# A change to a kernel

A Trainium2 kernel in raw Bass. Each change is traced through the code before it is run; then its result is given, and at the end why.

## The inputs

The reference program's inputs, by name, type and shape:

~~~text
x: float32 [3125, 256]
src: int32 [50000]
dst: int32 [50000]
edge_attr_128: float32 [50000, 128]
edge_type_8: int32 [50000]
edge_weight: float32 [50000]
node_vec1: float32 [3125, 1]
node_vec1_n2: float32 [3125, 1]
L0_gnn_W1: float32 [256, 256]
L0_gnn_al1: float32 [4, 64]
L0_gnn_ar1: float32 [4, 64]
L0_gnn_W2: float32 [256, 256]
L0_gnn_al2: float32 [4, 64]
L0_gnn_ar2: float32 [4, 64]
L1_gnn_z_in: float32 [512, 256]
L1_gnn_z_out: float32 [512, 256]
L1_gnn_W_cent: float32 [1, 256]
L1_gnn_b_cent: float32 [256]
L1_gnn_W_vor: float32 [1, 256]
L1_gnn_b_vor: float32 [256]
L1_gnn_W_sum: float32 [128, 256]
L1_gnn_b_sum: float32 [256]
L2_gnn_weight: float32 [8, 8192]
L3_gnn_c1_w1: float32 [256, 256]
L3_gnn_c1_b1: float32 [256]
L3_gnn_c1_w2: float32 [256, 256]
L3_gnn_c1_b2: float32 [256]
L3_gnn_c1_g: float32 [256]
L3_gnn_c1_b: float32 [256]
L3_gnn_bn1_g: float32 [256]
L3_gnn_bn1_b: float32 [256]
L3_gnn_c2_w1: float32 [256, 256]
L3_gnn_c2_b1: float32 [256]
L3_gnn_c2_w2: float32 [256, 256]
L3_gnn_c2_b2: float32 [256]
L3_gnn_c2_g: float32 [256]
L3_gnn_c2_b: float32 [256]
L3_gnn_bn2_g: float32 [256]
L3_gnn_bn2_b: float32 [256]
~~~

## The kernel

This version passes the check below. Parts that the changes do not touch are left out, as marked.

~~~python
import math
from contextlib import ExitStack
import concourse.bass as bass
from concourse import mybir
ALU = mybir.AluOpType
ACT = mybir.ActivationFunctionType
AX = mybir.AxisListType
F32 = mybir.dt.float32
I32 = mybir.dt.int32
BF16 = mybir.dt.bfloat16
U8 = mybir.dt.uint8
P = 128
N = 3125
E = 50000
D = 256
HEADS = 4
HD = D // HEADS
KD = D // P
AD = 128
RELS = 8
NT = -(-N // P)
NP = NT * P
EC = -(-E // P) + 1
EP = EC * P
HC = EC // 2
PAIRS = EC // 2
T = PAIRS + NT - 1
UB = PAIRS // 2
RING = 28
RELEASE = 3
TURN = 20
NHOT = 5
LAG = 4
PAD_NODE = NP - 1
BIG = 1.0e30
# ... lines 36 to 47 stand in the diff
ARING = 64
ALOAD = 4
GROUP = 7
# ... lines 51 to 65 left out
        self.sem = sem
        self.at = 0
def gnn_program(nc, t, out):
# ... lines 69 to 71 left out
    def psum(name, shape, dt=F32, scope=None):
        return (scope or life).enter_context(nc.psum_tensor(name, shape, dt))
    phase_sems = []
    def sem(name):
        phase_sems.append(nc.alloc_semaphore(name))
        return phase_sems[-1]
    def lasting_sem(name):
        return life.enter_context(nc.semaphore(name))
# ... lines 80 to 92 left out
    acc = sb("acc", [P, NT, W_GAT])
# ... lines 94 to 96 left out
    ident = sb("ident", [P, P])
    before = sb("before", [P, P])
# ... lines 99 to 115 left out
    stats = sb("stats", [P, NT, 6])
    mv = sb("mv", [P, NT, 2])
    rstd = sb("rstd", [P, NT])
    shift = sb("shift", [P, NT])
    pair_landed = [Signal(lasting_sem(f"pair_landed{k}")) for k in range(RING)]
    class Steps:
        def __init__(self, tag, scope, gat, attr=None, signals=sem, by_row=()):
# ... lines 123 to 138 left out
            for u in range(PAIRS):
                at = pair_landed[u % RING]
                at.at += 16 * pool_chunks(u, gat, by_row)
                self.landed.append(at.at)
    def gather_pairs(pool, g, table, index, ring):
        for u in range(PAIRS):
            if u >= RING:
                pool.wait_ge(g.slot_free, u - RING + 1 + RELEASE)
            for j in range(pool_chunks(u, g.gat, g.by_row)):
                pool.indirect_dma_start(
# ... lines 149 to 154 stand in the diff
                      table.rearrange("n f -> (n f)").bitcast(U8)[bass.ds(row, ROW)].unsqueeze(0))           .then_inc(g.rows_landed[n % 2], 16)
    def sp_gather_rows(sp, tag, g, table, index, ring):
        for n, u in enumerate(g.by_row):
            if u >= RING:
                sp.wait_ge(g.slot_free, u - RING + 1 + RELEASE)
            if n >= 2:
                sp.wait_ge(g.rows_landed[n % 2], 16 * P * (n // 2))
            for q in range(0, SP_ROWS, ROW_REGS):
                w = min(ROW_REGS, SP_ROWS - q)
                at = [sp.alloc_register(f"{tag}_at{n}_{q + k}") for k in range(w)]
                sp.reg_load(at, index[n:n + 1, q:q + w])
                for k in range(w):
                    fetch_row(sp, g, n, q + k, at[k], table, ring)
# ... lines 168 to 174 stand in the diff
            act.wait_ge(g.step_done, done)
            act.sem_inc(g.slot_free, 1)
            act.wait_ge(pair_landed[u % RING].sem, g.landed[u])
# ... lines 178 to 180 left out
            act.sem_inc(g.pair_ready, 1)
            n, share = u // ROW_STEP, u % ROW_STEP
            if n < len(g.by_row):
                rest = P - SP_ROWS
                for k in range(rest * share // ROW_STEP, rest * (share + 1) // ROW_STEP):
                    p = SP_ROWS + k
                    if k % ROW_REGS == 0:
                        w = min(ROW_REGS, P - p)
                        at = [act.alloc_register(f"{tag}_at{n}_{p + x}") for x in range(w)]
                        act.reg_load(at, index[n:n + 1, p:p + w])
                    fetch_row(act, g, n, p, at[k % ROW_REGS], table, ring)
    def ready_pairs(act, tag, g, ring):
        lasts = [act.alloc_register(f"{tag}_last{k}") for k in range(RING)]
        done = act.alloc_register(f"{tag}_done")
        with act.Fori(0, PAIRS // RING) as i:
            act.reg_load(lasts, lastT[0:1, bass.ds(RING * i, RING)])
            for k in range(RING):
# ... lines 198 to 200 left out
                act.sem_inc(g.slot_free, 1)
                act.wait_ge(pair_landed[k].sem, 32 * i + g.landed[k])
                act.copy(ring[:, k, :, D:D + HEADS],
                         exC[:, bass.ds(u, 1), :, :].rearrange("p u j h -> p (u j) h"))
                for j in range(2):
                    for h in range(HEADS):
                        part_of_row = ring[:, k, j, h * HD:(h + 1) * HD]
                        last = act.activation(part_of_row, part_of_row, ACT.Copy,
                                              scale=exC[:, bass.ds(u, 1), j, h])
                last.then_inc(g.pair_ready, 1)
    def load_sorted_attr(sp, g, half, aring, between=None):
        rows = attr_d[half * HC * P:(half + 1) * HC * P, :].rearrange("(p c) f -> p c f", p=P)
        n = HC // ALOAD
        for q in range(n + 1):
            if q < n:
                if q >= ARING // ALOAD:
                    sp.wait_ge(g.attr_done, NHOT + ALOAD * (q + 1) - ARING + NT - 1)
                at = ALOAD * q % ARING
                sp.dma_start(aring[:, at:at + ALOAD, :], rows[:, ALOAD * q:ALOAD * (q + 1), :])\
                  .then_inc(g.attr_landed[q % 4], 16)
            if q:
                sp.wait_ge(g.attr_landed[(q - 1) % 4], 16 * ((q - 1) // 4 + 1))
                sp.sem_inc(g.attr_ready, ALOAD)
# ... lines 224 to 230 stand in the diff
        row = 32 * (2 + (g.attr or 0))
        rest = NT - 1
        def make_hot(s, k):
            dve.wait_ge(g.step_done, s + 1)
            if g.gat:
                last = dve.tensor_tensor(
                    hot[:, k % NHOT, :, :], lane[:, :].unsqueeze(1).to_broadcast([P, 2, P]),
# ... lines 238 to 245 left out
        def make_attr_hot(s, k, slot):
            dve.wait_ge(g.attr_done, s + 1)
            dve.wait_ge(g.attr_ready, s + 1)
            dve.tensor_scalar(hot_a[:, k % NHOT, :], lane[:, :],
                              aring[:, slot, AW - 1:AW],
                              minus_tile[:, g.attr, bass.ds(s, 1)], ALU.subtract, ALU.is_equal)\
               .then_inc(g.attr_hot_made, 1)
        def add_step(s, k, tile):
            dve.wait_ge(g.step_done, s + (NHOT + 1))
            dve.wait_ge(g.added, s + NHOT)
            dve.tensor_tensor(acc[:, tile, 0:g.width], acc[:, tile, 0:g.width],
                              ps[k % NHOT][:, 0:g.width], ALU.add).then_inc(g.added, 1)
        def add_attr(s, k, tile):
            dve.wait_ge(g.attr_done, s + (NHOT + 1))
            dve.wait_ge(g.attr_added, s + NHOT)
            dve.tensor_tensor(acc_a[:, tile, :], acc_a[:, tile, :], ps_a[k % NHOT][:, 0:AW - 1],
                              ALU.add).then_inc(g.attr_added, 1)
        def at_tile(q):
# ... lines 264 to 272 left out
        def turn(i, first=False):
            dve.reg_load(regs, tiles[row:row + 1, bass.ds(TURN * i, TURN)])
            for k in range(TURN):
                s = TURN * i + k
                if first and k == LAG and between is not None:
                    between()
                make_hot(s, k)
                if g.attr is not None:
                    make_attr_hot(s, k, at_attr_slot(k))
                if not first or k >= LAG:
# ... lines 283 to 297 stand in the diff
        row = 32 * (g.attr or 0)
        pe.sem_inc(g.step_done, NHOT)
        pe.sem_inc(g.added, NHOT)
# ... lines 301 to 307 stand in the diff
                if g.attr is not None:
                    pe.reg_alu(attr_slot, regs[k], 5, ALU.logical_shift_right)
                    pe.reg_alu(attr_slot, attr_slot, ARING - 1, ALU.bitwise_and)
                    slot = pe.snap(attr_slot, min_val=0, max_val=ARING - 1)
                    pe.wait_ge(g.attr_hot_made, s + 1)
                    pe.wait_ge(g.attr_added, s + 1)
                    pe.matmul(ps_a[k % NHOT][:, 0:AW - 1], hot_a[:, k % NHOT, :],
                              aring[:, slot, 0:AW - 1], start=True, stop=True).then_inc(g.attr_done, 1)
                pe.reg_alu(main_slot, regs[k], 31, ALU.bitwise_and)
                slot = pe.snap(main_slot, min_val=0, max_val=RING - 1)
                pe.reg_alu(pairs, regs[k], 11, ALU.logical_shift_right)
                pe.reg_alu(need, pairs, 1, ALU.max)
                pe.wait_ge(g.hot_made, s + 1)
                pe.wait_ge(g.added, s + 1)
                pe.wait_ge(g.pair_ready, need)
                for j in range(2):
# ... lines 324 to 329 stand in the diff
    masks = shared[:, 0:MASKS].bitcast(U8)
    mask = masks.rearrange("p (j n) -> p j n", j=EC)
    e = shared[:, MASKS:SHARED].rearrange("p (j h) -> p j h", j=EC)
    abuf = sb("abuf", [P, BUFS, GROUP, AW], scope=gat)
    reset_b = sb("reset_b", [P, EC], scope=gat)
    reset_e = sb("reset_e", [P, EC], scope=gat)
    attr_pos = sb("attr_pos", [P, EC], I32, gat)
    src_f = sb("src_f", [P, EC], scope=gat)
# ... lines 338 to 340 left out
    ends = sb("ends", [P, NT], scope=gat)
# ... lines 342 to 352 left out
    def carve(area, at, shape, dt=F32):
# ... lines 354 to 361 left out
    ring_flat = ring[:, :, :, :].rearrange("p r j f -> p (r j f)")
# ... lines 363 to 396 left out
    stage = carve(arena_flat, 0, (5, D))
# ... lines 398 to 408 left out
    rest = carve(arena_flat, 5490, (2 * HEADS * NT,))
    aring = carve(arena_flat, 0, (ARING, AW))
    hot = carve(arena_flat, ARING * AW, (NHOT, 2, P))
    hot_a = carve(arena_flat, ARING * AW + NHOT * 2 * P, (NHOT, P))
# ... lines 413 to 416 left out
    ps = banks + [wide[0][:, 0, :]]
    ps_a = [bank[:, W_GAT:W_GAT + AW - 1] for bank in ps]
# ... lines 419 to 427 left out
    s_consts, s_ready, s_src, s_srcf, s_ids, s_last_load, s_edge_rows, s_w, s_low = (
        sem(x) for x in ("constants_int", "constants_ready", "src_load", "src_floats", "ids_load", "last_load", "rows_load",
                         "projection_load", "lo_written"))
    s_x = [sem(f"x_load{k}") for k in range(5)]
    s_enc_zero, s_enc_in, s_enc, s_sig, s_term = (
        sem(x) for x in ("enc_zeroed", "enc_load", "encoded", "sigmoids", "terms_added"))
# ... lines 434 to 438 left out
        sem(x) for x in ("rank_total", "rank_prefix", "attr_places", "ints", "lo_turned", "lo_copied"))
    s_stats, s_root, s_scale, s_wx, s_row, s_turn, s_turned, s_proj, s_feat = (
        sem(x) for x in ("ln0_stats", "ln0_root", "ln0_scale", "projection_ready", "row_made", "row_turned",
                         "turn_copied", "projected", "feat_copied"))
# ... lines 443 to 445 left out
        sem(x) for x in ("rows_divided", "rows_negated", "rows_raised", "table_ready", "ones_column"))
    s_src_hot, s_dst_hot, s_abs, s_look, s_pick, s_sum = (
# ... lines 448 to 451 left out
        sem(x) for x in ("scores", "edge_columns", "carries", "columns_turned", "raised", "weights_written",
                         "weight_rows", "weights_turned"))
    s_sp, s_cmp, s_tiles, s_expand, s_expanded, s_rel, s_rt, s_acol, s_abound, s_acmp, s_atile = (
        sem(x) for x in ("last_spread", "steps_cmp", "steps_tile", "steps_expand", "steps_expanded", "steps_rel",
                         "steps_turned", "attr_columns", "attr_bounds", "attr_cmp", "attr_tiles"))
    steps = [Steps(f"ga{l}", gat, True, l) for l in range(2)]
    def wait_from(eng, signal, value):
        if value > 0:
            eng.wait_ge(signal, value)
# ... lines 461 to 468 left out
    def load_weights(sp, l):
        w, al, ar = weights[l]
        sp.dma_start(wx[l][:, :, 0:D], w.rearrange("(c p) m -> p c m", p=P)).then_inc(s_w, 16)
# ... lines 472 to 492 left out
        load_sorted_attr(sp, steps[l], l, aring, between=(lambda q: load_terms(sp, q)) if l else None)
    def pool_scatter(pool, l):
        pool.wait_ge(s_pos, l + 1)
        for g in range(GROUPS * l, GROUPS * (l + 1)):
            at = GROUP * g
# ... lines 498 to 503 left out
    def rank_half(dve, h):
        at = h * HC
# ... lines 506 to 690 left out
    def pe_project(pe, l):
        pe.wait_ge(s_wx, l + 1)
        for n in range(NT + 1):
            if n < NT:
                pe.wait_ge(s_row, NT * l + n + 1)
                wait_from(pe, s_turned, NT * l + n - 1)
                for c in range(KD):
                    last = pe.transpose(banks[n % 2][:, c * P:(c + 1) * P], hrow[:, n % 3, c * P:(c + 1) * P],
                                        ident[:, :])
                last.then_inc(s_turn, 1)
            if l == 0 and n == 14:
                rank_prefix(pe, 1)
            if n >= 1:
                k = n - 1
                pe.wait_ge(s_turned, NT * l + k + 1)
                wait_from(pe, s_feat, NT * l + k - 1)
                for c in range(KD):
                    last = pe.matmul(banks[2 + k % 2][:, 0:DX], turned[:, k % 2, c * P:(c + 1) * P],
                                     wx[l][:, c, :], start=(c == 0), stop=(c == KD - 1))
                last.then_inc(s_proj, 1)
    def copy_turned(eng, copy, l, n):
        eng.wait_ge(s_turn, NT * l + n + 1)
        wait_from(eng, s_proj, NT * l + n - 1)
        copy(turned[:, n % 2, :], banks[n % 2][:, 0:D]).then_inc(s_turned, 1)
# ... lines 715 to 891 left out
        for way, (reset, source, target) in enumerate(((reset_b, e, m), (reset_e, m, v))):
# ... lines 893 to 941 left out
        for way in range(2):
# ... lines 943 to 1135 left out
    X = sb("X", [P, NT, D])
    HB = sb("HB", [P, NT, D])
    def middle():
        s_in = [sem(f"mid_load{c}") for c in range(6)]
        s_inx = [sem(f"mid_load_x{c}") for c in range(6)]
        s_w, s_b, s_zero, s_deg, s_blocks = (
            sem(x) for x in ("mid_weights", "mid_bias", "mid_zero", "mid_degrees", "mid_blocks"))
        s_zin = [sem(f"mid_z_in{k}") for k in range(6)]
        s_zout = [sem(f"mid_z_out{k}") for k in range(6)]
        s_att, s_neg, s_exp, s_norm, s_ln, s_root, s_shift, s_h, s_h2 = (
            sem(x) for x in ("mid_att", "mid_neg", "mid_exp", "mid_moments", "mid_logs", "mid_roots", "mid_shifts",
                             "mid_first", "mid_second"))
        s_at, s_atc, s_sum, s_u, s_ht, s_htc, s_rel = (
            sem(x) for x in ("mid_attr_turned", "mid_attr_copied", "mid_attr_projected", "mid_sum_taken",
                             "mid_turned", "mid_turn_copied", "mid_related"))
# ... lines 1151 to 1154 left out
        NST = 4
        with ExitStack() as scope:
# ... lines 1157 to 1172 left out
            stage = sb("mid_stage", [P, NST, RELS, D], scope=scope)
            p_attr = [psum(f"mid_p_attr{k}", [P, 512], scope=scope) for k in range(2)]
            p_turn = [psum(f"mid_p_turn{k}", [P, 512], scope=scope) for k in range(2)]
# ... lines 1176 to 1190 left out
            with nc.Block() as block:
# ... lines 1192 to 1278 left out
                def _(act):
# ... lines 1280 to 1289 left out
                    act.dma_start(wsum[:, :], t["L1_gnn_W_sum"]).then_inc(s_w, 16)
# ... lines 1291 to 1294 left out
                    for i in range(NT + 6):
                        if 15 <= i + 9 < NT:
                            copy_attr(i + 9)
                        if i < NT:
                            act.wait_ge(s_att, i + 1)
                            if i >= 3:
                                act.wait_ge(s_norm, i - 1)
                            act.activation(neg[:, i % 3, :], acc[:, i, 0:D], ACT.Relu, scale=-1.0)\
                               .then_inc(s_neg, 1)
                        if 2 <= i < NT + 4:
                            act.wait_ge(s_norm, i - 1)
# ... lines 1306 to 1311 left out
                        if 2 <= i < NT + 4:
                            act.wait_ge(s_ln, i - 1)
                            act.activation(root[:, i % 3, :], root[:, i % 3, :], ACT.Exp, scale=-0.5)\
                               .then_inc(s_root, 1)
# ... lines 1316 to 1321 left out
                        if 2 <= i < NT + 4:
                            act.wait_ge(s_shift, i - 1)
                        n = i - 2
                        if 0 <= n < NT:
                            act.activation(HB[:, n, :], X[:, n, :], ACT.Relu, bias=move[:, i % 3, 0:1],
                                           scale=root[:, i % 3, 0:1]).then_inc(s_h, 1)
                        n = i - 4
                        if 0 <= n < NT:
                            if n >= 3:
                                act.wait_ge(s_ht, n - 2)
                            act.activation(h2[:, n % 3, :], X[:, n, :], ACT.Relu, bias=move[:, i % 3, 1:2],
                                           scale=root[:, i % 3, 1:2]).then_inc(s_h2, 1)
# ... lines 1334 to 1340 left out
                def _(dve):
# ... lines 1342 to 1351 left out
                    def add_degrees(k):
                        dve.wait_ge(s_sum, k + 1)
# ... lines 1354 to 1358 left out
                    for i in range(NT + 6):
# ... lines 1360 to 1373 left out
                        if 2 <= i < NT + 4:
                            last.then_inc(s_norm, 1)
# ... lines 1376 to 1395 left out
                        if 0 <= n < NT:
                            dve.wait_ge(s_ht, n + 1)
                            if n >= 2:
                                dve.wait_ge(s_rel, 4 * (n - 1))
                            dve.tensor_copy(ht[:, n % 2, :], p_turn[n % 2][:, 0:D]).then_inc(s_htc, 1)
# ... lines 1401 to 1407 left out
                        if 2 <= i < NT + 4:
                            dve.wait_ge(s_root, i - 1)
                            dve.scalar_tensor_tensor(out=move[:, i % 3, :], in0=mom[:, i % 3, :, 0], scalar=-1.0,
                                                     in1=root[:, i % 3, :], op0=ALU.mult, op1=ALU.mult)\
                               .then_inc(s_shift, 1)
# ... lines 1413 to 1422 left out
    def tail():
        convs = ("c1", "c2")
        CH = [(4 * r, min(4 * r + 4, NT)) for r in range(-(-NT // 4))]
        NR = len(CH)
        WIDTHS = [min(N, b * P) - a * P for a, b in CH]
        ring = sb("t_ring", [P, RING, 2, D])
        used = [0]
        def small(*shape):
            at = used[0]
            used[0] += math.prod(shape)
            names = " ".join("abc"[:len(shape)])
# ... lines 1434 to 1441 stand in the diff
        b2 = sb("t_b2", [P, 2, KD])
        gb = sb("t_gb", [P, 2, 2, 2, KD])
        eps = sb("t_eps", [P, 2])
        ht = small(4, D)
        stage = small(5, D)
        tmp = sb("t_tmp", [P, 6, D])
# ... lines 1448 to 1460 stand in the diff
        row_rel = sb("t_row_rel", [len(BY_ROW), P], I32)
        g_rel = Steps("agr", life, False, by_row=BY_ROW)
        g_conv = [Steps(f"ag{tag}", life, False, by_row=BY_ROW) for tag in convs]
        s_rows, s_row_at = sem("t_row_edges"), sem("t_row_at")
# ... lines 1465 to 1472 stand in the diff
            for x in ("turned", "even_copied", "odd_copied", "convolved", "evicted", "coefs", "sqrt", "normed",
                      "normed_again"))
        s_back, s_sum, s_out, s_outp = (sem(x) for x in ("t_back", "t_out_sum", "t_out_ready", "t_out_ready_odd"))
        s_rect = sem("t_out_rectified")
        s_fin = [sem(f"t_out_stored{k}") for k in range(5)]
        def wait_from(eng, signal, value):
            if value > 0:
# ... lines 1480 to 1489 stand in the diff
            act.activation(stage[:, n % 5, :], stage[:, n % 5, :], ACT.Relu).then_inc(s_relu, 1)
# ... lines 1491 to 1648 stand in the diff
            dve_coefs(dve, z, 1)
        def act_odd(act, n):
            act.wait_ge(s_sum, n + 1)
            act.activation(tmp[:, n % 6, :], tmp[:, n % 6, :], ACT.Relu).then_inc(s_rect, 1)
        with nc.Block() as block:
            @block.sync
            def _(sp):
                chunk = ROW_STEP * 2 * P
# ... lines 1657 to 1661 left out
                for z, tag in enumerate(convs):
                    for w, goal in ((t[f"L3_gnn_{tag}_w1"], W1), (t[f"L3_gnn_{tag}_w2"], W2)):
                        sp.dma_start(goal[:, z, :, :], w.rearrange("(c p) m -> p c m", p=P)).then_inc(s_w, 16)
                    sp.dma_start(b1[:, z, :], t[f"L3_gnn_{tag}_b1"].unsqueeze(0).to_broadcast([P, D]))\
                      .then_inc(s_w, 16)
                    sp.dma_start(b2[:, z, :], t[f"L3_gnn_{tag}_b2"].rearrange("(c p) -> p c", p=P),
                                 allow_slow_non_contiguous=True).then_inc(s_w, 16)
                    for q, name in enumerate((f"L3_gnn_{tag}", f"L3_gnn_bn{z + 1}")):
                        for k, v in enumerate(("_g", "_b")):
                            sp.dma_start(gb[:, z, q, k, :], t[name + v].rearrange("(c p) -> p c", p=P),
                                         allow_slow_non_contiguous=True).then_inc(s_w, 16)
# ... lines 1673 to 1678 left out
                for k in range(4):
                    sp.wait_ge(s_out, 3 * k + 3)
                    sp.wait_ge(s_outp, 3 * k + 3)
                    sp.dma_start(rows[:, 6 * k:6 * k + 6, :], X[:, 6 * k:6 * k + 6, :]).then_inc(s_fin[k], 16)
                sp.wait_ge(s_out, (NT + 1) // 2)
                sp.dma_start(out[(NT - 1) * P:N, :], X[0:N - (NT - 1) * P, NT - 1, :]).then_inc(s_fin[4], 16)
                for k in range(5):
                    sp.wait_ge(s_fin[k], 16)
# ... lines 1687 to 1694 stand in the diff
                        pool.memset(acc[:, :, 0:D], 0.0).then_inc(s_zero, 1)
                    for k in range(5):
                        pool.wait_ge(stored[k], 16 * 5 * (z + 1))
                    gather_pairs(pool, g_conv[z], feat_d, srcC, ring)
                for n in range(1, NT, 2):
                    pool.wait_ge(s_rect, n // 2 + 1)
                    pool.tensor_tensor(X[:, n, :], X[:, n, :], tmp[:, n % 6, :], ALU.add).then_inc(s_outp, 1)
            @block.scalar
            def _(act):
# ... lines 1704 to 1710 stand in the diff
                    act_gather_rows(act, f"ag{tag}", g_conv[z], feat_d, row_src, ring)
                    act_convolve(act, z)
                    act_sqrt(act, z, 0)
                    for r in range(NR):
                        act_norm(act, z, 0, r, s_n1[z], ACT.Relu)
                    act_sqrt(act, z, 1)
                    for r in range(NR):
                        act_norm(act, z, 1, r, s_n2[z], ACT.Identity if z else ACT.Relu)
# ... lines 1719 to 1730 left out
            def _(dve):
                dve.memset(eps[:, 0:1], LN_EPS)
                dve.memset(eps[:, 1:2], BN_EPS).then_inc(s_eps, 1)
                dve.wait_ge(s_rows, 32)
                dve.scalar_tensor_tensor(out=row_rel[:, :], in0=row_src[:, :], scalar=float(RELS), in1=row_type[:, :],
                                         op0=ALU.mult, op1=ALU.add)
                dve.drain()
                dve.tensor_scalar(row_rel[:, :], row_rel[:, :], float(ROW), None, ALU.mult)
# ... lines 1739 to 1752 stand in the diff
                            dve_bias(dve, 1, n)
                for n in range(NT + 1):
# ... lines 1755 to 1761 stand in the diff
                        dve.scalar_tensor_tensor(out=X[:, k, :], in0=tmp[:, k % 6, :], scalar=0.0, in1=X[:, k, :],
# ... lines 1763 to 1785 stand in the diff
    life.close()
def kernel(**inputs):
# ... lines 1788 to 1818 left out
~~~

## The check

Each version is built for the chip and then run in the instruction-level simulator with its race detector on. The run must end, and the outputs must be finite and agree with the reference within bounds. A version can fail by a data race, a semaphore race, a deadlock, NaN or inf, wrong values, a read of memory that it has not written, or a refusal by the build. The simulator fills memory that was never written with NaN and refuses most reads of bytes that still belong to an earlier tile.

## Change 1, to the kernel above

~~~diff
--- before.py
+++ after.py
@@ -36,12 +36,14 @@
 LN_EPS = 1e-5
 BN_EPS = 1e-5
 ROW_STEP = 14
-BY_ROW = tuple(range(ROW_STEP, PAIRS - 1, ROW_STEP))
+NOTES = 172
+PEEL = 2
+SAFE = PAIRS
+BY_ROW = tuple(range(ROW_STEP, NOTES, ROW_STEP))
 SP_ROWS = 64
 ROW_REGS = 32
 ROW = 4 * D
 LASTS = 14
-LATE = 13
 W_GAT = D + HEADS + 1
 DX = D + 2 * HEADS
 AW = 130
@@ -149,6 +151,16 @@
                     out=ring[:, u % RING, j, 0:D], out_offset=None, in_=table,
                     in_offset=bass.IndirectOffsetOnAxis(ap=index[:, u, j:j + 1], axis=0),
                 ).then_inc(pair_landed[u % RING].sem, 16)
+            if not g.gat and u - 2 >= NOTES:
+                pool_note(pool, g, u - 2)
+        if not g.gat:
+            for u in range(PAIRS - 2, PAIRS):
+                pool_note(pool, g, u)
+    def pool_note(pool, g, u):
+        if u == NOTES:
+            pool.wait_ge(g.pair_ready, NOTES)
+        pool.wait_ge(pair_landed[u % RING].sem, g.landed[u])
+        pool.sem_inc(g.pair_ready, 1)
     def fetch_row(eng, g, n, p, at, table, ring):
         row = bass.RuntimeValue.of_register_unchecked(at, min_val=0, max_val=(table.shape[0] - 1) * ROW)
         eng.dma_start(ring[p:p + 1, g.by_row[n] % RING, 1, 0:D].bitcast(U8),
@@ -168,7 +180,7 @@
     def act_gather_rows(act, tag, g, table, index, ring):
         lasts = [act.alloc_register(f"{tag}_last{k}") for k in range(LASTS)]
         done = act.alloc_register(f"{tag}_done")
-        for u in range(PAIRS):
+        for u in range(NOTES):
             if u % LASTS == 0:
                 act.reg_load(lasts, lastT[0:1, u:u + LASTS])
             act.reg_alu(done, lasts[u % LASTS], 1, ALU.max)
@@ -224,7 +236,7 @@
             if between is not None:
                 between(q)
         sp.sem_inc(g.attr_ready, NT)
-    def add_steps(dve, tag, g, hot, ps, acc, hot_a=None, aring=None, ps_a=None, between=None):
+    def add_steps(dve, tag, g, hot, ps, acc, hot_a=None, aring=None, ps_a=None, between=None, late=None):
         regs = [dve.alloc_register(f"{tag}_tiles{k}") for k in range(TURN)]
         main_tile, attr_tile, attr_slot = (dve.alloc_register(f"{tag}_{x}")
                                            for x in ("tile", "attr_tile", "attr_slot"))
@@ -283,15 +295,22 @@
                     add_step(s - LAG, k + TURN - LAG, at_tile(k))
                     if g.attr is not None:
                         add_attr(s - LAG, k + TURN - LAG, at_attr_tile(k))
+                if late is not None and isinstance(i, int) and i:
+                    late(s)
         turn(0, first=True)
-        with dve.Fori(1, T // TURN) as i:
+        ends = T // TURN - (PEEL if late is not None else 0)
+        with dve.Fori(1, ends) as i:
+            turn(i)
+        for i in range(ends, T // TURN):
             turn(i)
         dve.reg_load(regs[0:LAG], tiles[row:row + 1, T:T + LAG])
         for k in range(LAG):
             add_step(T - LAG + k, T - LAG + k, at_tile(k))
             if g.attr is not None:
                 add_attr(T - LAG + k, T - LAG + k, at_attr_tile(k))
-    def multiply_steps(pe, tag, g, ring, hot, ps, hot_a=None, aring=None, ps_a=None):
+            if late is not None:
+                late(T + k)
+    def multiply_steps(pe, tag, g, ring, hot, ps, hot_a=None, aring=None, ps_a=None, late=None):
         regs = [pe.alloc_register(f"{tag}_slots{k}") for k in range(TURN)]
         main_slot, attr_slot, pairs, need = (pe.alloc_register(f"{tag}_{x}")
                                              for x in ("slot", "attr_slot", "pairs", "need"))
@@ -301,7 +320,7 @@
         if g.attr is not None:
             pe.sem_inc(g.attr_done, NHOT)
             pe.sem_inc(g.attr_added, NHOT)
-        with pe.Fori(0, T // TURN) as i:
+        def turn(i):
             pe.reg_load(regs, slots[row:row + 1, bass.ds(TURN * i, TURN)])
             for k in range(TURN):
                 s = TURN * i + k
@@ -324,6 +343,13 @@
                     last = pe.matmul(ps[k % NHOT][:, 0:g.width], hot[:, k % NHOT, j, :],
                                      ring[:, slot, j, 0:g.width], start=(j == 0), stop=(j == 1))
                 last.then_inc(g.step_done, 1)
+                if late is not None and isinstance(i, int):
+                    late(s)
+        ends = T // TURN - (PEEL if late is not None else 0)
+        with pe.Fori(0, ends) as i:
+            turn(i)
+        for i in range(ends, T // TURN):
+            turn(i)
     gat = ExitStack()
     ring = sb("ring", [P, RING, 2, W_GAT], scope=gat)
     arena = sb("arena", [P, ARENA], scope=gat)
@@ -1434,8 +1460,13 @@
             return shared[:, at:used[0]].rearrange(f"p ({names}) -> p {names}", **dict(zip("abc", shape)))
         hot = small(NHOT, 2, P)
         ring_flat = ring[:, :, :, :].rearrange("p r j f -> p (r j f)")
-        AT = ring_flat[:, 0:KD * NP].rearrange("p (c n) -> p c n", c=KD)
-        G = ring_flat[:, KD * NP:2 * KD * NP].rearrange("p (c n) -> p c n", c=KD)
+        def chunk_of(r, way):
+            at = 4 * D * (2 * r + way)
+            return ring_flat[:, at:at + 4 * D].rearrange("p (c m) -> p c m", c=KD)
+        G = [chunk_of(r, 0) for r in range(NR)]
+        AT = [chunk_of(r, 1) for r in range(NR)]
+        def of_tile(n):
+            return G[n // 4], (n % 4) * P
         W1 = small(2, KD, D)
         W2 = small(2, KD, D)
         b1 = sb("t_b1", [P, 2, D])
@@ -1448,13 +1479,13 @@
         bn = sb("t_bn", [P, KD, NR, 6])
         bmv = sb("t_bmv", [P, KD, 2])
         bsc = sb("t_bsc", [P, KD, 2])
-        ps = [psum(f"t_ps{k}", [P, 512]) for k in range(NHOT)]
-        pt = [psum(f"t_pt0", [P, 512]), ps[4]]
+        step_banks = [psum(f"t_ps{k}", [P, 512]) for k in range((NHOT + 1) // 2)]
+        ps = [step_banks[k // 2][:, k % 2 * D:(k % 2 + 1) * D] for k in range(NHOT)]
+        p_turn = [psum(f"t_pt{k}", [P, 512]) for k in range(3)]
         pf = [psum(f"t_pf{k}", [P, 512]) for k in range(2)]
-        p_turn, p_proj = pt + ps[0:2], pf + ps[2:4]
+        p_proj = [pf[k // 2][:, k % 2 * D:(k % 2 + 1) * D] for k in range(4)]
         PAIR = [(2 * q, min(2 * q + 2, NT)) for q in range(-(-NT // 2))]
         NQ = len(PAIR)
-        LN_GROUPS = [(0, 2), (2, 8), (8, 16), (16, NT)]
         feat_rows = feat_d.rearrange("(n p) f -> n p f", p=P)
         row_src = sb("t_row_src", [len(BY_ROW), P], I32)
         row_type = sb("t_row_type", [len(BY_ROW), P], I32)
@@ -1465,8 +1496,8 @@
         s_w, s_eps, s_var, s_root, s_shift, s_norm, s_ht, s_htc, s_zero = (
             sem(x) for x in ("t_weights", "t_eps_set", "t_moments", "t_roots", "t_shifts", "t_normed", "t_turned",
                              "t_turn_copied", "t_zeroed"))
-        s_proj, s_bias, s_relu, s_relu_odd, s_htc_late = (
-            sem(x) for x in ("t_projected", "t_biased", "t_rectified", "t_rectified_odd", "t_turn_copied_late"))
+        s_proj, s_bias, s_relu, s_stats, s_log = (
+            sem(x) for x in ("t_projected", "t_biased", "t_rectified", "t_row_stats", "t_logs"))
         stored = [sem(f"t_stored{k}") for k in range(5)]
         s_at, s_ata, s_atd, s_p, s_g, s_coef, s_sqrt, s_n1, s_n2 = (
             [sem(f"t_{tag}_{x}") for tag in convs]
@@ -1480,10 +1511,7 @@
                 eng.wait_ge(signal, value)
         def sp_store_feat(sp, z):
             for n in range(NT):
-                if z == 0 and n % 2:
-                    sp.wait_ge(s_relu_odd, n // 2 + 1)
-                else:
-                    sp.wait_ge(s_relu, (NT + 1) // 2 + n + 1 if z else n // 2 + 1)
+                sp.wait_ge(s_relu, NT * z + n + 1)
                 sp.dma_start(feat_rows[n, :, :], stage[:, n % 5, :]).then_inc(stored[n % 5], 16)
         def act_rectify(act, z, n):
             act.wait_ge(s_bias, NT * z + n + 1)
@@ -1491,158 +1519,150 @@
         def dve_bias(dve, z, n):
             dve.wait_ge(s_proj, NT * z + n + 1)
             wait_from(dve, stored[n % 5], 16 * (5 * z + n // 5))
-            dve.tensor_tensor(stage[:, n % 5, :], p_proj[n % 4][:, 0:D], b1[:, z, :], ALU.add).then_inc(s_bias, 1)
+            dve.tensor_tensor(stage[:, n % 5, :], p_proj[n % 4], b1[:, z, :], ALU.add).then_inc(s_bias, 1)
         def pe_project(pe, z, n, source):
             wait_from(pe, s_bias, NT * z + n - 3)
             for c in range(KD):
-                last = pe.matmul(p_proj[n % 4][:, 0:D], source(c), W1[:, z, c, :], start=(c == 0), stop=(c == KD - 1))
+                last = pe.matmul(p_proj[n % 4], source(c), W1[:, z, c, :], start=(c == 0), stop=(c == KD - 1))
             last.then_inc(s_proj, 1)
-        def pool_rectify(pool, n):
-            pool.wait_ge(s_bias, n + 1)
-            pool.tensor_scalar(stage[:, n % 5, :], stage[:, n % 5, :], 0.0, None, ALU.max).then_inc(s_relu_odd, 1)
-        def dve_copy_turned(dve, n):
-            dve.wait_ge(s_ht, n + 1)
-            dve.wait_ge(s_proj, n - 3)
-            dve.tensor_copy(ht[:, n % 4, :], p_turn[n % 4][:, 0:D]).then_inc(s_htc_late, 1)
-        def wait_copied(pe, n):
-            if n >= 0:
-                pe.wait_ge(s_htc, min(n + 1, LATE))
-            if n >= LATE:
-                pe.wait_ge(s_htc_late, n - LATE + 1)
-        def group_of(n):
-            return next(g for g, (a, b) in enumerate(LN_GROUPS) if a <= n < b)
-        def dve_normalise(dve):
-            def roots(g):
-                a, b = LN_GROUPS[g]
-                dve.wait_ge(s_root, g + 1)
-                dve.reciprocal(rstd[:, a:b], rstd[:, a:b])
-                dve.drain()
-                dve.scalar_tensor_tensor(out=shift[:, a:b], in0=mv[:, a:b, 0], scalar=-1.0, in1=rstd[:, a:b],
-                                         op0=ALU.mult, op1=ALU.mult).then_inc(s_shift, 1)
-            biased = 0
-            for g, (a, b) in enumerate(LN_GROUPS):
-                for n in range(a, b):
-                    dve.bn_stats(stats[:, n, :], X[:, n, :])
-                    if g == len(LN_GROUPS) - 1 and n >= a + 4:
-                        dve_bias(dve, 0, biased)
-                        biased += 1
-                dve.drain()
-                for n in range(a, b):
-                    last = dve.bn_aggr(mv[:, n, :], stats[:, n, :])
-                last.then_inc(s_var, 1)
-                roots(g)
-            for n in range(biased, NT):
-                if LATE <= n + 2 < NT:
-                    dve_copy_turned(dve, n + 2)
+        def wait_tile(eng, g, n):
+            eng.wait_ge(g.added, NHOT + SAFE + n)
+        def dve_rows_late(dve, s):
+            n = s - SAFE - LAG
+            if 0 <= n < NT:
+                wait_tile(dve, g_rel, n)
+                dve.bn_stats(stats[:, n, :], X[:, n, :]).then_inc(s_stats, 1)
+            n = s - SAFE - LAG - 6
+            if 0 <= n < NT:
+                if n == 0:
+                    dve.wait_ge(s_w, 16 * 16)
                 dve_bias(dve, 0, n)
-        def act_normalise(act):
-            for j in range(NT + 5):
-                for g, (a, b) in enumerate(LN_GROUPS):
-                    if j == (0, 1, 4, 9)[g]:
-                        act.wait_ge(s_var, g + 1)
-                        act.activation(rstd[:, a:b], mv[:, a:b, 1], ACT.Sqrt, bias=eps[:, 0:1]).then_inc(s_root, 1)
+            n = s - SAFE - LAG
+            if 0 <= n < NT:
+                dve.wait_ge(s_stats, n + 1)
+                dve.bn_aggr(mv[:, n, :], stats[:, n, :]).then_inc(s_var, 1)
+            n = s - SAFE - LAG - 1
+            if 0 <= n < NT:
+                dve.wait_ge(s_root, n + 1)
+                dve.scalar_tensor_tensor(out=shift[:, n:n + 1], in0=mv[:, n:n + 1, 0], scalar=-1.0,
+                                         in1=rstd[:, n:n + 1], op0=ALU.mult, op1=ALU.mult).then_inc(s_shift, 1)
+        def pe_rows_late(pe, s):
+            n = s - SAFE - 3
+            if 0 <= n < NT:
+                pe.wait_ge(s_norm, n + 1)
+                wait_from(pe, s_htc, n - 2)
+                for c in range(KD):
+                    last = pe.transpose(p_turn[n % 3][:, c * P:(c + 1) * P], HB[:, n, c * P:(c + 1) * P], ident[:, :])
+                last.then_inc(s_ht, 1)
+            n = s - SAFE - 5
+            if 0 <= n < NT:
+                if n == 0:
+                    pe.wait_ge(s_w, 16 * 16)
+                pe.wait_ge(s_htc, n + 1)
+                pe_project(pe, 0, n, lambda c: ht[:, n % 4, c * P:(c + 1) * P])
+        def act_rows(act):
+            for j in range(NT + 6):
                 if j < NT:
-                    act.wait_ge(s_shift, group_of(j) + 1)
-                    act.activation(HB[:, j, :], X[:, j, :], ACT.Relu, bias=shift[:, j:j + 1],
-                                   scale=rstd[:, j:j + 1]).then_inc(s_norm, 1)
-                if 1 <= j <= LATE:
-                    n = j - 1
+                    act.wait_ge(s_var, j + 1)
+                    act.activation(rstd[:, j:j + 1], mv[:, j:j + 1, 1], ACT.Ln, bias=eps[:, 0:1]).then_inc(s_log, 1)
+                n = j - 2
+                if 0 <= n < NT:
                     act.wait_ge(s_ht, n + 1)
                     wait_from(act, s_proj, n - 3)
-                    act.copy(ht[:, n % 4, :], p_turn[n % 4][:, 0:D]).then_inc(s_htc, 1)
-                if j >= 5 and (j - 5) % 2 == 0:
-                    act_rectify(act, 0, j - 5)
-        def pe_normalise(pe):
-            for n in range(NT + 2):
-                if n < NT:
-                    pe.wait_ge(s_norm, n + 1)
-                    wait_copied(pe, n - 4)
-                    for c in range(KD):
-                        last = pe.transpose(p_turn[n % 4][:, c * P:(c + 1) * P], HB[:, n, c * P:(c + 1) * P],
-                                            ident[:, :])
-                    last.then_inc(s_ht, 1)
-                if n >= 2:
-                    wait_copied(pe, n - 2)
-                    pe_project(pe, 0, n - 2, lambda c: ht[:, (n - 2) % 4, c * P:(c + 1) * P])
-        def pe_convolve(pe, z):
+                    act.copy(ht[:, n % 4, :], p_turn[n % 3][:, 0:D]).then_inc(s_htc, 1)
+                if j < NT:
+                    act.wait_ge(s_log, j + 1)
+                    act.activation(rstd[:, j:j + 1], rstd[:, j:j + 1], ACT.Exp, scale=-0.5).then_inc(s_root, 1)
+                n = j - 6
+                if 0 <= n < NT:
+                    act_rectify(act, 0, n)
+                n = j - 1
+                if 0 <= n < NT:
+                    act.wait_ge(s_shift, n + 1)
+                    act.activation(HB[:, n, :], X[:, n, :], ACT.Relu, bias=shift[:, n:n + 1],
+                                   scale=rstd[:, n:n + 1]).then_inc(s_norm, 1)
+        def pe_convolve_late(pe, z, s):
             def turn_pair(q):
                 a0, a1 = PAIR[q]
-                if q >= 4:
-                    pe.wait_ge((s_ata, s_atd)[q % 2][z], (q - 4) // 2 + 1)
+                wait_tile(pe, g_conv[z], a1 - 1)
+                if q >= 3:
+                    pe.wait_ge((s_ata, s_atd)[(q - 3) % 2][z], (q - 3) // 2 + 1)
                 for n in range(a0, a1):
                     for c in range(KD):
                         at = c * 2 * P + (n - a0) * P
-                        last = pe.transpose(p_turn[q % 4][:, at:at + P], acc[:, n, c * P:(c + 1) * P], ident[:, :])
+                        last = pe.transpose(p_turn[q % 3][:, at:at + P], acc[:, n, c * P:(c + 1) * P], ident[:, :])
                 last.then_inc(s_at[z], 1)
             def chunk(r):
                 a0, a1 = CH[r]
                 pe.wait_ge(s_ata[z], r + 1)
                 pe.wait_ge(s_atd[z], min(r + 1, NQ // 2))
                 for c in range(KD):
-                    if r >= 2:
-                        pe.wait_ge(s_g[z], KD * (r - 2) + c + 1)
+                    if r >= 1:
+                        pe.wait_ge(s_g[z], KD * (r - 1) + c + 1)
                     for a in range(KD):
-                        last = pe.matmul(p_proj[(KD * r + c) % 4][:, 0:(a1 - a0) * P], W2[:, z, a, c * P:(c + 1) * P],
-                                         AT[:, a, a0 * P:a1 * P], start=(a == 0), stop=(a == KD - 1))
+                        last = pe.matmul(pf[c][:, 0:(a1 - a0) * P], W2[:, z, a, c * P:(c + 1) * P],
+                                         AT[r][:, a, 0:(a1 - a0) * P], start=(a == 0), stop=(a == KD - 1))
                     last.then_inc(s_p[z], 1)
-            pe.wait_ge(g_conv[z].added, T + NHOT)
-            for r in range(NR + 1):
-                for q in range(2 * r, min(2 * r + 2, NQ)):
-                    turn_pair(q)
-                if r:
-                    chunk(r - 1)
+            q, odd = divmod(s - SAFE - 3, 2)
+            if 0 <= q < NQ and not odd:
+                turn_pair(q)
+            r, rest = divmod(s - SAFE - 8, 4)
+            if 0 <= r < NR and not rest:
+                chunk(r)
         def copy_turned(eng, copy, z, q):
             a0, a1 = PAIR[q]
             eng.wait_ge(s_at[z], q + 1)
-            copy(AT[:, :, a0 * P:a1 * P],
-                 p_turn[q % 4][:, :].rearrange("p (c m) -> p c m", c=KD)[:, :, 0:(a1 - a0) * P])\
+            copy(AT[q // 2][:, :, q % 2 * 2 * P:q % 2 * 2 * P + (a1 - a0) * P],
+                 p_turn[q % 3][:, :].rearrange("p (c m) -> p c m", c=KD)[:, :, 0:(a1 - a0) * P])\
                 .then_inc((s_ata, s_atd)[q % 2][z], 1)
         def act_convolve(act, z):
             def evict(r):
                 a0, a1 = CH[r]
                 for c in range(KD):
                     act.wait_ge(s_p[z], KD * r + c + 1)
-                    act.activation(G[:, c, a0 * P:a1 * P], p_proj[(KD * r + c) % 4][:, 0:(a1 - a0) * P], ACT.Identity,
+                    act.activation(G[r][:, c, 0:(a1 - a0) * P], pf[c][:, 0:(a1 - a0) * P], ACT.Identity,
                                    bias=b2[:, z, c:c + 1]).then_inc(s_g[z], 1)
-            for r in range(NR + 1):
-                if r >= 2:
-                    evict(r - 2)
-                if 2 * r < NQ:
-                    copy_turned(act, act.copy, z, 2 * r)
+            for r in range(NR):
+                copy_turned(act, act.copy, z, 2 * r)
+                if r >= 1:
+                    evict(r - 1)
             evict(NR - 1)
         def act_norm(act, z, q, r, signal, func):
             a0, a1 = CH[r]
             for c in range(KD):
-                act.activation(G[:, c, a0 * P:a1 * P], G[:, c, a0 * P:a1 * P], func, bias=bsc[:, c, 1:2],
+                act.activation(G[r][:, c, 0:(a1 - a0) * P], G[r][:, c, 0:(a1 - a0) * P], func, bias=bsc[:, c, 1:2],
                                scale=bsc[:, c, 0:1]).then_inc(signal, 1)
         def act_sqrt(act, z, q):
             act.wait_ge(s_coef[z], 2 * q + 1)
-            act.activation(bsc[:, :, 0], bmv[:, :, 1], ACT.Sqrt, bias=eps[:, 1:2]).then_inc(s_sqrt[z], 1)
+            act.activation(bsc[:, :, 0], bmv[:, :, 1], ACT.Ln, bias=eps[:, 1:2]).then_inc(s_sqrt[z], 1)
+            act.wait_ge(s_sqrt[z], 2 * q + 1)
+            act.activation(bsc[:, :, 0], bsc[:, :, 0], ACT.Exp, scale=-0.5).then_inc(s_sqrt[z], 1)
             act.wait_ge(s_coef[z], 2 * q + 2)
         def dve_stats(dve, signal, r):
             for c in range(KD):
                 dve.wait_ge(signal, KD * r + c + 1)
-                dve.bn_stats(bn[:, c, r, :], G[:, c, CH[r][0] * P:CH[r][0] * P + WIDTHS[r]])
+                dve.bn_stats(bn[:, c, r, :], G[r][:, c, 0:WIDTHS[r]])
         def dve_coefs(dve, z, q):
             dve.drain()
             for c in range(KD):
                 last = dve.bn_aggr(bmv[:, c, :], bn[:, c, :, :].rearrange("p r s -> p (r s)"))
             last.then_inc(s_coef[z], 1)
-            dve.wait_ge(s_sqrt[z], q + 1)
-            dve.reciprocal(bsc[:, :, 0], bsc[:, :, 0])
-            dve.drain()
+            dve.wait_ge(s_sqrt[z], 2 * q + 2)
             dve.tensor_tensor(bsc[:, :, 0], bsc[:, :, 0], gb[:, z, q, 0, :], ALU.mult)
             dve.drain()
             dve.tensor_tensor(bmv[:, :, 0], bmv[:, :, 0], bsc[:, :, 0], ALU.mult)
             dve.drain()
             dve.tensor_tensor(bsc[:, :, 1], gb[:, z, q, 1, :], bmv[:, :, 0], ALU.subtract).then_inc(s_coef[z], 1)
+        def dve_convolve_late(dve, z, s):
+            q, odd = divmod(s - SAFE - LAG - 4, 2)
+            if 0 <= q < NQ and not odd and q % 2:
+                copy_turned(dve, dve.tensor_copy, z, q)
+            r, rest = divmod(s - SAFE - LAG - 10, 4)
+            if 0 <= r < NR and not rest:
+                dve_stats(dve, s_g[z], r)
         def dve_convolve(dve, z):
-            for r in range(NR + 1):
-                if r >= 2:
-                    dve_stats(dve, s_g[z], r - 2)
-                if 2 * r + 1 < NQ:
-                    copy_turned(dve, dve.tensor_copy, z, 2 * r + 1)
-            dve_stats(dve, s_g[z], NR - 1)
+            for s in range(T + LAG, SAFE + LAG + 11 + 4 * NR):
+                dve_convolve_late(dve, z, s)
             dve_coefs(dve, z, 0)
             for r in range(NR):
                 dve_stats(dve, s_n1[z], r)
@@ -1687,8 +1707,6 @@
             @block.gpsimd
             def _(pool):
                 gather_pairs(pool, g_rel, rel_d, relC, ring)
-                for n in range(1, NT, 2):
-                    pool_rectify(pool, n)
                 for z in range(2):
                     if z:
                         pool.wait_ge(s_at[0], NQ)
@@ -1704,7 +1722,7 @@
                 act.wait_ge(s_row_at, 1)
                 act_gather_rows(act, "agr", g_rel, rel_d, row_rel, ring)
                 act.wait_ge(s_eps, 1)
-                act_normalise(act)
+                act_rows(act)
                 for z, tag in enumerate(convs):
                     for k in range(5):
                         act.wait_ge(stored[k], 16 * 5 * (z + 1))
@@ -1739,14 +1757,13 @@
                 dve.tensor_scalar(row_src[:, :], row_src[:, :], float(ROW), None, ALU.mult)
                 dve.drain()
                 dve.sem_inc(s_row_at, 1)
-                add_steps(dve, "agr", g_rel, hot, ps, X)
-                dve.drain()
-                dve.wait_ge(s_w, 16 * 16)
-                dve_normalise(dve)
+                add_steps(dve, "agr", g_rel, hot, ps, X, late=lambda s: dve_rows_late(dve, s))
+                for s in range(T + LAG, SAFE + LAG + 6 + NT):
+                    dve_rows_late(dve, s)
                 for z, tag in enumerate(convs):
                     if z:
                         dve.wait_ge(s_zero, 1)
-                    add_steps(dve, f"ag{tag}", g_conv[z], hot, ps, acc)
+                    add_steps(dve, f"ag{tag}", g_conv[z], hot, ps, acc, late=lambda s: dve_convolve_late(dve, z, s))
                     dve_convolve(dve, z)
                     if z == 0:
                         for n in range(NT):
@@ -1755,7 +1772,7 @@
                     if n < NT:
                         dve.wait_ge(s_back, n + 1)
                         wait_from(dve, s_outp, (n - 4) // 2)
-                        dve.tensor_tensor(tmp[:, n % 6, :], pt[n % 2][:, 0:D], HB[:, n, :], ALU.add).then_inc(s_sum, 1)
+                        dve.tensor_tensor(tmp[:, n % 6, :], p_turn[n % 3][:, 0:D], HB[:, n, :], ALU.add).then_inc(s_sum, 1)
                     if n >= 1 and n % 2:
                         k = n - 1
                         dve.wait_ge(s_sum, k + 1)
@@ -1763,23 +1780,26 @@
                                                  op0=ALU.max, op1=ALU.add).then_inc(s_out, 1)
             @block.tensor
             def _(pe):
-                multiply_steps(pe, "agr", g_rel, ring, hot, ps)
-                pe.wait_ge(s_w, 16 * 16)
-                pe_normalise(pe)
+                multiply_steps(pe, "agr", g_rel, ring, hot, ps, late=lambda s: pe_rows_late(pe, s))
+                for s in range(T, SAFE + 5 + NT):
+                    pe_rows_late(pe, s)
                 for z, tag in enumerate(convs):
-                    multiply_steps(pe, f"ag{tag}", g_conv[z], ring, hot, ps)
-                    pe_convolve(pe, z)
+                    multiply_steps(pe, f"ag{tag}", g_conv[z], ring, hot, ps, late=lambda s: pe_convolve_late(pe, z, s))
+                    for s in range(T, SAFE + 5 + 4 * NR):
+                        pe_convolve_late(pe, z, s)
                     if z == 0:
                         for r, (a0, a1) in enumerate(CH):
                             pe.wait_ge(s_n2[z], KD * (r + 1))
                             for n in range(a0, a1):
-                                pe_project(pe, 1, n, lambda c: G[:, c, n * P:(n + 1) * P])
+                                chunk, at = of_tile(n)
+                                pe_project(pe, 1, n, lambda c: chunk[:, c, at:at + P])
                 for r, (a0, a1) in enumerate(CH):
                     pe.wait_ge(s_n2[1], KD * (r + 1))
                     for n in range(a0, a1):
-                        wait_from(pe, s_sum, n - 1)
+                        wait_from(pe, s_sum, n - 2)
+                        chunk, at = of_tile(n)
                         for c in range(KD):
-                            last = pe.transpose(pt[n % 2][:, c * P:(c + 1) * P], G[:, c, n * P:(n + 1) * P],
+                            last = pe.transpose(p_turn[n % 3][:, c * P:(c + 1) * P], chunk[:, c, at:at + P],
                                                 ident[:, :])
                         last.then_inc(s_back, 1)
     tail()
~~~

### Trace

1. Hunks in order.
- Constants: `NOTES = 172`, `PEEL = 2`, `SAFE = 196`; `BY_ROW` becomes 14..168, 12 entries.
- `gather_pairs`: `pool_note` waits on `pair_landed` and increments `pair_ready`.
- `act_gather_rows`: 172 trips.
- `add_steps`, `multiply_steps`: the last two turns are unrolled and call `late`.
- Tail buffers: `G`, `AT` become seven chunks each inside `ring`.
- PSUM: `ps` is five halves of three banks, `p_turn` three banks, `p_proj` four halves of two banks.
- Normalisation is rewritten with `s_stats`, `s_log` and Ln/Exp; `pool_rectify` and the late copies go.
- Convolution and statistics run in `late`; the coefficients use Ln/Exp.
- The final transposes rotate over three `p_turn` banks.

2. Sizes: PAIRS = 196, NT = 25, T = 220, giving 11 turns. The peeled turns are i = 9, 10, so s = 180..219. `ACT` loads `lasts` at u = 168 from columns 168:182, inside 196. Row share n = 11 covers u = 154..167 and fetches pair 168. The counts fit.

3. Can Pool starve on `slot_free`? At u = 195 it needs 195-28+1+3 = 171, and `ACT` raises 172. At u = 174 `pool_note` waits `pair_ready` >= 172; pairs up to 174 are already issued, so `ACT` can finish pair 171. Notes 172..193 come in the loop, 194 and 195 after it: 24 increments, total 196. The `if u == NOTES` wait puts every Pool increment after ACT's last, so no count can be met by either of two writers.

4. Is a tile finished at `wait_tile`? A step is one (pair, tile) with pair + tile = s if each step advances one of them, as T = PAIRS + NT - 1 suggests; the lines that build the lists are left out. Tile n then ends by step 195+n. The wait asks added >= 5+196+n, which is exactly steps 0..195+n. DVE at s = 200+n has already issued add 196+n, so its own wait is reachable.

5. Do the chunks overwrite live ring slots? The ring holds 28*512 = 14336 floats; fourteen chunks of 1024 fill it exactly. `AT[r]` is slots 4r+2, 4r+3, holding pairs 170+4r, 171+4r. It is first written after PE's transpose at s = 199+4r, and the next step uses pair >= 176+4r. The Trainium skill says matmuls complete in program order, so `s_at` covers those reads. `G[r]` is later. For r = 6, s = 223, past all steps.

6. Does the new row pipeline deadlock? PE at s = 199+m waits `s_norm` m+1. That needs DVE's shift m, at s = 201+m. Its `make_hot` needs steps through 196+m and its add needs step 197+m, both already issued by PE. Bias m-5 needs PE's projection at 196+m. ACT at j = m needs the transpose of m-2 (PE s = 197+m), and at j = m+1 needs variance m+1, which DVE gives at 201+m before shift m. First trip m = 0 has no transpose m-2 and no bias m-5 in play; last trip m = 24 runs in the trailing loops (PE to s = 225, DVE to s = 230). No cycle.

7. Convolution: chunk r at s = 204+4r needs the odd copy q = 2r+1, made by DVE at 206+4r. There DVE's add of step 202+4r is available, and its stats r-1 need evict(r-1), after PE's chunk at 200+4r. Last: chunk 6 at s = 228 in `range(220, 229)`; stats 6 at s = 234 in `range(224, 239)`. It advances. `s_sqrt` values 1, 2, 3, 4 match their waits.

8. PSUM total: 3 + 3 + 2 = 8 banks. `ps[0]`, `ps[1]` share step bank 0; `ps[2]`, `ps[3]` bank 1; `ps[4]` is alone. Does one group's `start=True` harm its neighbour? It clears bits, not data, and each two-matmul group finishes before the next starts on PE, so the values survive.

9. Can PE write and DVE read the same bank together? In a turn DVE issues `make_hot(s, k)`, then `add_step(s - LAG, k + TURN - LAG, ...)`. PE's step s waits only `hot_made` >= s+1, `added` >= s+1 (adds through s-5) and `pair_ready`. Nothing there waits for add s-4. Take s = 20: PE writes `ps[0]`, while DVE adds step 16 out of `ps[1]`; both are `step_banks[0]`, all partitions. DVE's wait `step_done` >= s-4+6 only asks that step 16 is done. At s = 22 it is `ps[2]` against `ps[3]`, bank 1. At s = 21 the pair is `ps[1]` and `ps[2]`, different banks. So residues 0 and 2 meet in a bank unordered, with the hot just made releasing PE as DVE begins the add.

10. By the Trainium skill's PSUM page, a TensorE write and a VectorE access to one bank and quadrant collide even at disjoint columns, and hardware does not arbitrate. Before this diff each `ps[k]` had its own [P, 512] bank, and the `added` wait ordered its reuse. In the attention phase `ps_a` shares the bank of `ps` for the same k, but DVE issues add_step before add_attr and PE waits for `attr_added` before it reuses the bank, so that is a different arrangement.

11. The same question for `p_proj`: n = 0 and 1 share `pf[0]`. `pe_project` for n = 1 has no effective `s_bias` wait, while `dve_bias` reads n = 0 after `s_proj` >= 1. A second unordered pair. `p_turn` uses whole banks; the final wait `s_sum` >= n-2 covers tile n-3. `pf[c]` is held by `s_g`.

12. Weighing: slot reuse, semaphore counts and progress close. The shared step banks do not. They are met in the first `agr` turns, well before the `p_proj` case, and recur twice in every five steps. Since bytes are disjoint, a detector that compares only bytes would let them by, which leaves a real chance of passing. The forecast is a PSUM bank conflict between PE's matmul into one half and DVE's add from the other.

Verdict before the run: it fails with a data race (chance of passing: 42 in 100).

### Result

The version failed with a data race.

~~~text
PsumBankConflict: PSUM bank conflict (core 0): PE WRITE(t_ps0) and the earlier DVE READ(t_ps0) both use PSUM bank 0, partitions 0-31, and nothing orders them: the earlier instruction is DVE instruction #3214 and engine PE is only synchronized with DVE instructions through #3207.
Prior Instruction I-31012 : DVE TensorTensor out=[dt.float32@X_set:R[DVE_tmp_31017][[6400, 128], [1, 256]]] in=[dt.float32@X_set:R[DVE_tmp_31017][[6400, 128], [1, 256]], dt.float32@t_ps0_set:[[512, 128], [1, 256]]] op=AluOpType.add  update:S[agr_added]++1
Current Instruction I-36357 :  PE Matmult out=[dt.float32@t_ps0_set+256:[[512, 128], [1, 256]]] in=[dt.float32@t_ring_set:R[PE_tmp_36355][[14336, 128], [1, 256]], dt.float32@shared_set+256:[[6468, 128], [1, 128]]] start_tensor_calc=True stop_tensor_calc=False tile_size=(128, 128) tile_position=(0, 0) 
~~~

## Trying a fix

Steps 9 and 11 found this fault. In bank 0, DVE #3214 reads half `ps[0]` of `t_ps0`, PE writes `ps[1]` at `+256` and knows DVE only through #3207: step 9's pairing, mirrored. Both directions need an order. Step 11's `p_proj` also needs alternating banks and a nearer wait.

~~~diff
--- before.py
+++ after.py
@@ -264,5 +264,6 @@
                .then_inc(g.attr_hot_made, 1)
         def add_step(s, k, tile):
-            dve.wait_ge(g.step_done, s + (NHOT + 1))
+            beside = 1 if not g.gat and k % NHOT in (0, 2) else 0
+            dve.wait_ge(g.step_done, s + (NHOT + 1 + beside))
             dve.wait_ge(g.added, s + NHOT)
             dve.tensor_tensor(acc[:, tile, 0:g.width], acc[:, tile, 0:g.width],
@@ -338,5 +339,5 @@
                 pe.reg_alu(need, pairs, 1, ALU.max)
                 pe.wait_ge(g.hot_made, s + 1)
-                pe.wait_ge(g.added, s + 1)
+                pe.wait_ge(g.added, s + (2 if not g.gat and k % NHOT in (0, 2) else 1))
                 pe.wait_ge(g.pair_ready, need)
                 for j in range(2):
@@ -1484,5 +1485,5 @@
         p_turn = [psum(f"t_pt{k}", [P, 512]) for k in range(3)]
         pf = [psum(f"t_pf{k}", [P, 512]) for k in range(2)]
-        p_proj = [pf[k // 2][:, k % 2 * D:(k % 2 + 1) * D] for k in range(4)]
+        p_proj = [pf[k % 2][:, k // 2 * D:(k // 2 + 1) * D] for k in range(4)]
         PAIR = [(2 * q, min(2 * q + 2, NT)) for q in range(-(-NT // 2))]
         NQ = len(PAIR)
@@ -1522,5 +1523,5 @@
             dve.tensor_tensor(stage[:, n % 5, :], p_proj[n % 4], b1[:, z, :], ALU.add).then_inc(s_bias, 1)
         def pe_project(pe, z, n, source):
-            wait_from(pe, s_bias, NT * z + n - 3)
+            wait_from(pe, s_bias, NT * z + n - 1)
             for c in range(KD):
                 last = pe.matmul(p_proj[n % 4], source(c), W1[:, z, c, :], start=(c == 0), stop=(c == KD - 1))
~~~

For residues 0 and 2, DVE's add t waits for step t+1, and PE's step s waits for add s-4, so both halves are idle at each handover. Projection n waits for bias n-2, given at DVE s = 204+n; PE's step 201+n, the latest that DVE needs there, precedes that wait. No cycle appears. The last such add, 217, has step 218. The remaining risk is a second fault in the new late work, never yet run. Chance of passing: 70 in 100.

The patched version passed the check.

The run confirms that the patched version meets the whole check; it was not run on a chip. The patch cures the fault: each added wait orders a pair that shares a bank. It gives up some overlap: adds of residues 0 and 2 wait one step longer, and at most two projections stay unread instead of four. The `p_proj` edits were never tested alone. "mirrored" is too loose: the reported add is s-1, where step 9 tested s-4. "Steps 9 and 11 found this fault" is too wide: step 11 found a separate fault, in `p_proj`, which the message does not name.

## Why change 1 failed

The rule is on the Trainium skill's PSUM page: a TensorE write and a VectorE read need an order per bank and quadrant, even at disjoint columns.

Step 9 leaves out one case. PE's `added` >= s+1 covers adds through s-5, so s-4 to s-1 are all open. A write to `ps[1]` is a step with s mod 5 = 1. Of the adds that read `ps[0]`, s-6 is covered, so the reported one is add s-1. Its own wait asks only that step s-1 is done, so step s may be writing the other half. The patch orders that case by making DVE wait for step t+1 before add t, at residues 0 and 2. PE's longer wait cures only the s-4 case.

Before the change each accumulator had its own bank, and `added` ordered its reuse.

On a chip. The harm would come when the accesses overlap: the PSUM page measures an error and wrong reads. This pair on a chip was not run.

The trace in hindsight. The trace's forecast was right. Step 9 decided it: adds newer than s-5 are unordered against PE's write, and one of them, s-4 or s-1, can share its bank.

Step 9 is incomplete. "So residues 0 and 2 meet in a bank unordered" tests only add s-4. With add s-1, residues 1 and 3 also meet. Step 12's "recur twice in every five steps" should read four in every five.

The result settles step 12's doubt about a detector that compares only bytes: the reported halves are disjoint. The second fault, in step 11, stands in the code but was not reported. The patched version lacks it: projections n and n+1 now use different banks, and projection n waits for bias n-2. Step 4 rested on left-out lines.

To carry over. When accumulators that had a PSUM bank each are packed two to a bank on the same partitions, check for every pair in one bank that a wait orders one engine's write against the other engine's read of the neighbour, testing every outstanding step and not only the oldest.
